# Reworked stage-0 schedule (layernorm, transposes, first value projections), start-up loads and memset, chunk split, and the final output tile

A Trainium2 kernel in raw Bass for eight cores, reviewed for correctness before it was run.

## The reference

~~~python
import numpy as np
import jax
import jax.numpy as jnp
def _softmax(x, axis=-1):
    return jax.nn.softmax(x, axis=axis)
def _gelu(x):
    return jax.nn.gelu(x, approximate=True)
def _silu(x):
    return jax.nn.silu(x)
def _sigmoid(x):
    return jax.nn.sigmoid(x)
def _layernorm(x, axis=-1, eps=1e-5):
    m = jnp.mean(x, axis=axis, keepdims=True)
    v = jnp.var(x, axis=axis, keepdims=True)
    return (x - m) / jnp.sqrt(v + eps)
def _scatter_add(tgt, idx, src, axis=0):
    return tgt.at[idx].add(src)
def _segment_sum(src, seg, n):
    return jax.ops.segment_sum(src, seg, n)
kernel_name = 'mk_recurrent_d1_jaxref_2048_9d3a5e'
def setup_inputs(seed: int = 0):
    np.random.seed(seed)
    _w = jnp.asarray
    def _L0_attn_setup():
        import jax, jax.numpy as jnp
        import numpy as np
        D_HEAD = 64
        WINDOW = 64
        ROPE_BASE = 10000.0
        def _rope(x):
            L, d = (x.shape[-2], x.shape[-1])
            half = d // 2
            inv_freq = 1.0 / ROPE_BASE ** (jnp.arange(half, dtype=jnp.float32) / half)
            ang = jnp.arange(L, dtype=jnp.float32)[:, None] * inv_freq
            cos, sin = (jnp.cos(ang), jnp.sin(ang))
            x1, x2 = (x[..., :half], x[..., half:])
            return jnp.concatenate([x1 * cos - x2 * sin, x1 * sin + x2 * cos], axis=-1)
        key = jax.random.key(seed)
        ks = jax.random.split(key, 4)
        B, L, D, H = (4, 2048, 2048, 2048)
        nh = H // D_HEAD
        S = 16
        u = jax.random.normal(ks[0], (B, L, D), jnp.float32)
        Wqkv = jax.random.normal(ks[1], (3 * H, D), jnp.float32) / np.sqrt(D)
        bqkv = jnp.zeros((3 * H,), jnp.float32)
        Wo = jax.random.normal(ks[2], (D, H), jnp.float32) / np.sqrt(H)
        bo = jnp.zeros((D,), jnp.float32)
        sinks = jax.random.normal(ks[3], (nh, S, D_HEAD), jnp.float32) / np.sqrt(D_HEAD)
        return {'u': u, 'Wqkv': Wqkv, 'bqkv': bqkv, 'Wo': Wo, 'bo': bo, 'sinks': sinks}
    _L0_attn_in = _L0_attn_setup()
    def _L0_ffn_setup():
        import jax, jax.numpy as jnp
        import numpy as np
        HIDDEN = 2048
        INTER = 8192
        BATCH, LOCAL_SEQ = (2, 4096)
        key = jax.random.key(seed)
        k1, k2, k3 = jax.random.split(key, 3)
        h_shard = jax.random.normal(k1, (BATCH, LOCAL_SEQ, HIDDEN), dtype=jnp.float32)
        w_gate_up = jax.random.normal(k2, (2 * INTER, HIDDEN), dtype=jnp.float32) * 0.02
        w_down = jax.random.normal(k3, (HIDDEN, INTER), dtype=jnp.float32) * 0.02
        return {'h_shard': h_shard, 'w_gate_up': w_gate_up, 'w_down': w_down}
    _L0_ffn_in = _L0_ffn_setup()
    _d = {
        "L0_attn_u": _L0_attn_in["u"],
        "L0_attn_Wqkv": _L0_attn_in["Wqkv"],
        "L0_attn_bqkv": _L0_attn_in["bqkv"],
        "L0_attn_Wo": _L0_attn_in["Wo"],
        "L0_attn_bo": _L0_attn_in["bo"],
        "L0_attn_sinks": _L0_attn_in["sinks"],
        "L0_ffn_w_gate_up": _L0_ffn_in["w_gate_up"],
        "L0_ffn_w_down": _L0_ffn_in["w_down"],
    }
    _x0 = _d["L0_attn_u"]
    _d["L0_attn_u"] = jax.random.normal(jax.random.fold_in(jax.random.key(seed), 1), (2, 4096, 2048), dtype=_x0.dtype)
    del _x0
    return _d
def reference(L0_attn_u, L0_attn_Wqkv, L0_attn_bqkv, L0_attn_Wo, L0_attn_bo, L0_attn_sinks, L0_ffn_w_gate_up, L0_ffn_w_down):
    def _L0_attn_ref(u, Wqkv, bqkv, Wo, bo, sinks):
        import jax, jax.numpy as jnp
        import numpy as np
        D_HEAD = 64
        WINDOW = 64
        ROPE_BASE = 10000.0
        def _rope(x):
            L, d = (x.shape[-2], x.shape[-1])
            half = d // 2
            inv_freq = 1.0 / ROPE_BASE ** (jnp.arange(half, dtype=jnp.float32) / half)
            ang = jnp.arange(L, dtype=jnp.float32)[:, None] * inv_freq
            cos, sin = (jnp.cos(ang), jnp.sin(ang))
            x1, x2 = (x[..., :half], x[..., half:])
            return jnp.concatenate([x1 * cos - x2 * sin, x1 * sin + x2 * cos], axis=-1)
        B, L, D = u.shape
        d, w = (D_HEAD, WINDOW)
        nh, S, _ = sinks.shape
        scale = 1.0 / np.sqrt(d)
        qkv = u @ Wqkv.T + bqkv
        q, k, v = jnp.split(qkv, 3, axis=-1)
        heads = lambda x: x.reshape(B, L, nh, d).transpose(0, 2, 1, 3)
        q, k, v = (heads(q), heads(k), heads(v))
        q, k = (_rope(q), _rope(k))
        nb = L // w
        Qb = q.reshape(B, nh, nb, w, d)
        Kb = k.reshape(B, nh, nb, w, d)
        Vb = v.reshape(B, nh, nb, w, d)
        blk = jnp.arange(nb)[:, None] + jnp.arange(-1, 2)[None, :]
        valid = (blk >= 0) & (blk < nb)
        blkc = jnp.clip(blk, 0, nb - 1)
        Kband = Kb[:, :, blkc].reshape(B, nh, nb, 3 * w, d)
        Vband = Vb[:, :, blkc].reshape(B, nh, nb, 3 * w, d)
        qpos = (jnp.arange(nb) * w)[:, None] + jnp.arange(w)
        kpos = ((blkc * w)[..., None] + jnp.arange(w)).reshape(nb, 3 * w)
        vmask = jnp.broadcast_to(valid[:, :, None], (nb, 3, w)).reshape(nb, 3 * w)
        mask = vmask[:, None, :] & (jnp.abs(qpos[:, :, None] - kpos[:, None, :]) <= w)
        s_band = jnp.einsum('bhnqd,bhnkd->bhnqk', Qb, Kband) * scale
        s_band = jnp.where(mask, s_band, -jnp.inf)
        s_sink = jnp.einsum('bhnqd,hsd->bhnqs', Qb, sinks) * scale
        p = jax.nn.softmax(jnp.concatenate([s_sink, s_band], axis=-1), axis=-1)
        O = jnp.einsum('bhnqs,hsd->bhnqd', p[..., :S], sinks) + jnp.einsum('bhnqk,bhnkd->bhnqd', p[..., S:], Vband)
        y = O.reshape(B, nh, L, d).transpose(0, 2, 1, 3).reshape(B, L, nh * d)
        return y @ Wo.T + bo
    def _L0_ffn_ref(h_shard, w_gate_up, w_down):
        import jax, jax.numpy as jnp
        import numpy as np
        HIDDEN = 2048
        INTER = 8192
        BATCH, LOCAL_SEQ = (2, 4096)
        batch, local_seq, hidden = h_shard.shape
        gate_up = jnp.einsum('bsh,oh->bso', h_shard, w_gate_up)
        gate, up = jnp.split(gate_up, 2, axis=-1)
        h = jax.nn.silu(gate) * up
        out = jnp.einsum('bsi,hi->bsh', h, w_down)
        return out
    x = L0_attn_u
    xn = _layernorm(x, axis=-1)
    s = _L0_attn_ref(xn, L0_attn_Wqkv, L0_attn_bqkv, L0_attn_Wo, L0_attn_bo, L0_attn_sinks)
    g = _silu(_L0_ffn_ref(xn, L0_ffn_w_gate_up, L0_ffn_w_down))
    x = x + s * g
    return x
~~~

## The kernel before

This version passed the check below.

~~~python
import numpy as np
from contextlib import ExitStack
import concourse.bass as bass
import concourse.mybir as mybir
from concourse.bass_utils import run_bass_kernel_spmd
F32 = mybir.dt.float32
BF16 = mybir.dt.bfloat16
AF = mybir.ActivationFunctionType
OP = mybir.AluOpType
B, L, D = 2, 4096, 2048
NCORE = 8
TOK = 1024
HALO = 64
EXT = TOK + 2 * HALO
NT = EXT // 128
DH, NH, NS = 64, 32, 16
NG = 8
NCH = 64
NEG = -1.0e30
BIG = 3.0e38
SW = 208
NSLOT_RING = 6
LO_CH = 23
CHUNKS = [2, 4, 2, 2, 2, 2, 2, 2, 5, 41]
NPT = 128
LAG = 5
def chunk_base(st):
    return sum(CHUNKS[:st])
def stage_units(st):
    out = []
    ch = list(range(chunk_base(st), chunk_base(st + 1)))
    halves = [(kind, c) for c in ch for kind in ("g", "u")]
    def half_chunk():
        if halves:
            kind, c = halves.pop(0)
            out.extend([(kind, c, 0), (kind, c, 1)])
    if st == 0:
        out.extend([("s", 0, 0), ("n", 0, 0), ("s", 0, 1), ("t", 0, 0), ("n", 0, 1), ("v", 0, 0),
                    ("t", 0, 1), ("v", 0, 1), ("s", 0, 2), ("n", 0, 2), ("v", 1, 0), ("v", 1, 1),
                    ("t", 0, 2), ("s", 0, 3), ("n", 0, 3), ("s", 0, 4), ("v", 0, 2), ("v", 1, 2),
                    ("t", 0, 3), ("n", 0, 4), ("s", 0, 5)])
        for tt in range(3, NT):
            out.append(("v", 0, tt))
            out.extend([(k, 0, tt + d) for k, d in (("t", 1), ("n", 2), ("s", 3)) if tt + d < NT])
            out.append(("v", 1, tt))
        out.extend([("g", 0, 0), ("g", 0, 1), ("u", 0, 0), ("u", 0, 1)])
        for i in range(2):
            out.extend([("q", st, i), ("q", st, i + 2)])
        for i in range(3):
            out.extend([("k", st, i), ("k", st, i + 3)])
        del halves[0:2]
    elif st < NG:
        for i in range(2):
            out.extend([("q", st, i), ("q", st, i + 2)])
            half_chunk()
        for i in range(3):
            out.extend([("k", st, i), ("k", st, i + 3)])
            half_chunk()
        if st >= 2:
            out.extend([("v", st, tt) for tt in range(NT)])
    while halves:
        half_chunk()
    return out
WEIGHT = {"s": 0, "n": 0, "t": 0, "q": 8, "k": 6, "v": 4, "g": 8, "u": 8}
NST = len(CHUNKS)
def steps_of(st):
    if st < 1 or st > NG:
        return 0, 0
    return 16 * (st - 1), 16 * st + (LAG if st == NG else 0)
def steps_after(st, k):
    lo, hi = steps_of(st)
    us = stage_units(st)
    w = [0 if i < 2 else WEIGHT[u[0]] for i, u in enumerate(us)]
    tot, before = sum(w), sum(w[:k])
    return range(lo + before * (hi - lo) // tot, lo + (before + w[k]) * (hi - lo) // tot)
def unit_table():
    idx = {}
    for st in range(NST):
        for u in stage_units(st):
            if u[0] not in "snt":
                idx[u] = len(idx)
    return idx
UNIT = unit_table()
NU = len(UNIT)
def slot_list():
    slots, end = [], []
    for st in range(NST):
        for kind, x, i in stage_units(st):
            if kind in "snt":
                continue
            if kind == "v":
                use = [("v", x, 0), ("v", x, 1)]
            elif kind == "q":
                use = [("q", x, i // 2)]
            elif kind == "k":
                use = [("k", x, i // 3)]
            else:
                use = [(kind, x, 0)]
            for w in use:
                if w not in slots:
                    slots.append(w)
                    end.append(0)
                end[slots.index(w)] = UNIT[(kind, x, i)] + 1
    for oc in range(16):
        for s in range(4):
            slots.append(("d", oc, s))
            end.append(NU + 10 * oc + 2 * s + 2)
        slots.append(("o", oc, 0))
        end.append(NU + 10 * oc + 10)
    return slots, end
SLOTS, SLOT_END = slot_list()
SLOT = {s: i for i, s in enumerate(SLOTS)}
NSLOT = len(SLOTS)
def buffer_of(i):
    return (i, 1) if i < 2 else (2 + (i - 2) % NSLOT_RING, (i - 2) // NSLOT_RING + 1)
Q_RANGE = [(0, 512), (512, 512)]
K_RANGE = [(0, 384), (384, 384), (768, 384)]
def build_program():
    nc = bass.Bass("TRN2", target_bir_lowering=False)
    def din(name, shape):
        return nc.dram_tensor(name, shape, F32, kind="ExternalInput").ap()
    d_u = din("u_ext", [EXT, D])
    d_ut = din("u_t", [16, 128, TOK])
    d_w = din("w_slots", [NSLOT, 128, 2048])
    d_bqk = din("b_qk", [128, 32])
    d_vb = din("v_bias", [NG, 256])
    d_bo = din("bo_pc", [128, 16])
    d_snk_t = din("sinks_t", [128, 16 * NS])
    d_snk_n = din("sinks_n", [16, NG * 256])
    d_cos = din("cos_t", [128, EXT])
    d_sin = din("sin_t", [128, EXT])
    d_msk = din("masks", [128, 3 * SW])
    d_id = din("ident", [128, 128])
    d_out = nc.dram_tensor("out_t", [16, 128, TOK], F32, kind="ExternalOutput").ap()
    d_o = nc.dram_tensor("o_scr", [16, 128, TOK], BF16, kind="Internal").ap()
    d_snk_bf = nc.dram_tensor("snk_scr", [16, NG * 256], BF16, kind="Internal").ap()
    base = (nc.sbuf_base + 63) // 64 * 64
    top = [base]
    def sb(name, shape, dt, at=None):
        per = int(np.prod(shape[1:])) * (4 if dt == F32 else 2)
        off = top[0] if at is None else at[0]
        t = nc.alloc_sbuf_tensor_at(name, shape, dt, offset=off)
        (top if at is None else at)[0] = off + (per + 31) // 32 * 32
        return t
    bo_pc = sb("bo_sb", [128, 16], F32)
    b_qk = sb("bqk_sb", [128, 32], F32)
    id_bf = sb("id_bf", [128, 128], BF16)
    stats = [sb(f"stats{i}", [128, 4, 6], F32) for i in range(2)]
    mv = [sb(f"mv{i}", [128, 2], F32) for i in range(2)]
    rstd = [sb(f"rstd{i}", [128, 1], F32) for i in range(2)]
    one = sb("one", [128, 1], F32)
    rt = sb("rt", [128, 1], F32)
    var = [sb(f"var{i}", [128, 1], F32) for i in range(2)]
    sq = [sb(f"sq{i}", [128, 1], F32) for i in range(2)]
    nmr = [sb(f"nmr{i}", [128, 1], F32) for i in range(2)]
    n2 = [sb(f"n2_{i}", [128, 2], F32) for i in range(2)]
    rs = [sb(f"rs{i}", [128, 2], F32) for i in range(4)]
    rc = [sb(f"rc{i}", [128, 2], F32) for i in range(2)]
    ring = [sb(f"w{i}", [128, 2048], BF16) for i in range(NSLOT_RING)]
    tg = [sb(f"tg{i}", [128, 512], F32) for i in range(2)]
    hg_at = top[0]
    hg = [sb(f"hg{i}", [128, 512], F32) for i in range(2)]
    xn_at = top[0]
    xn = sb("xn", [128, 16, EXT], BF16)
    lo_at = top[0]
    h_lo = sb("h_lo", [128, LO_CH, TOK], BF16)
    hi_at = top[0]
    h_hi = sb("h_hi", [128, NCH - LO_CH, TOK], BF16)
    rest_at = top[0]
    def hid(c):
        return h_lo[:, c, :] if c < LO_CH else h_hi[:, c - LO_CH, :]
    at = [lo_at]
    u_tok = [sb(f"u_tok{i}", [128, D], F32, at) for i in range(4)]
    xn_tok = [sb(f"xn_tok{i}", [128, D], BF16, at) for i in range(2)]
    assert at[0] <= hi_at
    at = [hi_at]
    q_pad = [sb(f"q_pad{i}", [128, 2, 16, 128], BF16, at) for i in range(2)]
    k_c = [sb(f"k_c{i}", [128, 2, NT, 128 + NS], BF16, at) for i in range(2)]
    v_t = [sb(f"v_t{i}", [128, NT, 256], BF16, at) for i in range(2)]
    v_lo = [sb(f"v_lo{i}", [128, NT, 256], BF16, at) for i in range(2)]
    early_at = [at[0] - NT * 512, at[0]]
    v_up = [sb(f"v_up{i}", [128, NT, 256], BF16, at) for i in range(2)]
    early = [nc.alloc_sbuf_tensor_at(f"early{i}", [128, 2048], BF16, offset=o)
             for i, o in enumerate(early_at)]
    x1s = [sb(f"x1s{i}", [128, 512], F32, at) for i in range(2)]
    tA = sb("tA", [128, 512], F32, at)
    tB = sb("tB", [128, 512], F32, at)
    tC = sb("tC", [128, 512], F32, at)
    xr = [sb(f"xr{i}", [128, 2, 512], BF16, at) for i in range(2)]
    cos_t = sb("cos_sb", [128, EXT], F32, at)
    sin_t = sb("sin_sb", [128, EXT], F32, at)
    sm = [sb(f"sm{i}", [128, 2 * SW], F32, at) for i in range(2)]
    p_bf = [sb(f"p{i}", [128, 2 * SW], BF16, at) for i in range(4)]
    pt_sb = [sb(f"pt{i}", [128, 512], BF16, at) for i in range(2)]
    o_buf = [sb(f"o_buf{i}", [128, TOK], BF16, at) for i in range(2)]
    vb = [sb(f"vb{i}", [128, 256], F32, at) for i in range(2)]
    snk_t = sb("snk_t", [128, 16 * NS], BF16, at)
    msk = sb("msk", [128, 3 * SW], BF16, at)
    att_end = at[0]
    assert att_end <= nc.sbuf_usable_end, (att_end, nc.sbuf_usable_end)
    buffers = early + ring
    at = [xn_at]
    o_sb = sb("o_sb", [128, 16, TOK], BF16, at)
    ob_x = [sb(f"ob{i}", [128, 512], F32, at) for i in range(2)]
    assert at[0] <= lo_at
    at = [hg_at]
    ob = [sb(f"ob{i + 2}", [128, 512], F32, at) for i in range(2)] + ob_x
    at = [rest_at]
    ut = [sb(f"ut{i}", [128, 512], F32, at) for i in range(4)]
    assert at[0] <= nc.sbuf_usable_end
    with ExitStack() as es:
        eg = es.enter_context
        def ps(name, shape, dt):
            return eg(nc.psum_tensor(name, shape, dt))
        bank = [ps(f"bank{i}", [128, 512], F32) for i in range(4)]
        with ExitStack() as ln:
            ps_tr = [ln.enter_context(nc.psum_tensor(f"ps_tr{i}", [128, 8, 128], BF16))
                     for i in range(4)]
        ps_s = [ps(f"ps_s{i}", [128, 512], F32) for i in range(2)]
        ps_t = ps("ps_t", [128, 1024], BF16)
        ps_o = ps("ps_o", [128, 512], F32)
        def sem(name):
            return eg(nc.semaphore(name))
        s_id = sem("s_id")
        s_u = [sem(f"s_u{i}") for i in range(4)]
        s_st = sem("s_st")
        s_one = sem("s_one")
        s_var = sem("s_var")
        s_sq = sem("s_sq")
        s_xn = sem("s_xn")
        s_tr = sem("s_tr")
        s_x0 = sem("s_x0")
        s_x1 = sem("s_x1")
        s_w = [sem(f"s_w{i}") for i in range(2 + NSLOT_RING)]
        s_mm = sem("s_mm")
        s_free = [sem(f"s_free{i}") for i in range(4)]
        s_tab = sem("s_tab")
        s_vb = [sem(f"s_vb{i}") for i in range(2)]
        s_snk = sem("s_snk")
        s_sk = sem("s_sk")
        s_z = sem("s_z")
        s_rope = sem("s_rope")
        s_rel = [sem(f"s_rel{i}") for i in range(2)]
        s_tg = sem("s_tg")
        s_sc = sem("s_sc")
        s_mx = sem("s_mx")
        s_ex = sem("s_ex")
        s_nm = sem("s_nm")
        s_tp = sem("s_tp")
        s_pt = sem("s_pt")
        s_av = sem("s_av")
        s_oe = sem("s_oe")
        s_vs = [sem(f"s_vs{i}") for i in range(2)]
        s_os = [sem(f"s_os{i}") for i in range(2)]
        s_ol = [sem(f"s_ol{i}") for i in range(4)]
        s_ut = [sem(f"s_ut{i}") for i in range(4)]
        s_gs = sem("s_gs")
        s_pr = sem("s_pr")
        s_ob = sem("s_ob")
        s_out = [sem(f"s_out{i}") for i in range(4)]
        block = eg(nc.Block())
        def n_ranges(r, p):
            return (r + 2 - p) // 2
        @block.sync
        def _(s):
            for tt in range(NT):
                if 2 <= tt <= 5:
                    s.wait_ge(s_w[tt - 2], 16)
                if tt >= 4:
                    s.wait_ge(s_xn, tt - 3)
                s.dma_start(out=u_tok[tt % 4][:],
                            in_=d_u[tt * 128:(tt + 1) * 128, :]).then_inc(s_u[tt % 4], 16)
                if tt < 2:
                    s.dma_start(out=vb[tt][:], in_=d_vb[tt:tt + 1, :].broadcast_to([128, 256])
                                ).then_inc(s_vb[tt], 16)
            s.dma_start(out=b_qk[:], in_=d_bqk).then_inc(s_tab, 16)
            s.dma_start(out=cos_t[:], in_=d_cos).then_inc(s_tab, 16)
            s.dma_start(out=sin_t[:], in_=d_sin).then_inc(s_tab, 16)
            s.dma_start(out=bo_pc[:], in_=d_bo).then_inc(s_tab, 16)
            s.wait_ge(s_snk, 48)
            def value_halves(g):
                n = UNIT[("v", g, NT - 1)]
                s.wait_ge(s_free[n % 4], n // 4 + 1)
                if g >= 2:
                    s.wait_ge(s_av, 16 * (g - 1))
                snk = d_snk_bf[:, g * 256:(g + 1) * 256].rearrange("p (o f) -> p o f", o=1)
                snk = snk.broadcast_to([16, NT, 256])
                s.dma_start(out=v_lo[g % 2][16:80], in_=v_t[g % 2][0:64]).then_inc(s_vs[g % 2], 16)
                s.dma_start(out=v_lo[g % 2][0:16], in_=snk).then_inc(s_vs[g % 2], 16)
                s.dma_start(out=v_up[g % 2][0:64], in_=v_t[g % 2][64:128]).then_inc(s_vs[g % 2], 16)
                s.dma_start(out=v_up[g % 2][64:80], in_=snk).then_inc(s_vs[g % 2], 16)
            value_halves(0)
            value_halves(1)
            s.wait_ge(s_z, 1)
            for g in range(NG):
                if g >= 2:
                    s.wait_ge(s_sc, 16 * (g - 1))
                for i in range(5):
                    r = 5 * g + i
                    s.wait_ge(s_rope, r + 1)
                    off, ln = Q_RANGE[i] if i < 2 else K_RANGE[i - 2]
                    for x in range(2):
                        for h in range(4):
                            row = 64 * (h % 2) + 32 * x
                            src = xr[r % 2][32 * h:32 * h + 32, x, 0:ln]
                            if i < 2:
                                col = 64 * (h % 2)
                                dst = q_pad[g % 2][row:row + 32, h // 2, 8 * i:8 * i + 8, col:col + 64]
                                src = src.rearrange("p (b q) -> p b q", q=64)
                            else:
                                dst = k_c[g % 2][row:row + 32, h // 2, 3 * i - 6:3 * i - 3, 0:128]
                                src = src.rearrange("p (b q) -> p b q", q=128)
                            s.dma_start(out=dst, in_=src).then_inc(s_rel[r % 2], 16)
                if g >= 2:
                    value_halves(g)
                if g >= 1 and g + 1 < NG:
                    gn = g + 1
                    n = UNIT[("v", gn - 2, NT - 1)]
                    s.wait_ge(s_free[n % 4], n // 4 + 1)
                    s.dma_start(out=vb[gn % 2][:], in_=d_vb[gn:gn + 1, :].broadcast_to([128, 256])
                                ).then_inc(s_vb[gn % 2], 16)
            s.wait_ge(s_os[0], 128)
            s.wait_ge(s_os[1], 128)
            for m in range(4):
                s.dma_start(out=ut[m][:], in_=d_ut[m // 2, :, (m % 2) * 512:(m % 2) * 512 + 512]
                            ).then_inc(s_ut[m], 16)
            s.wait_ge(s_mm, NU)
            for i in range(4):
                s.dma_start(out=o_sb[:, 4 * i:4 * i + 4, :],
                            in_=d_o[4 * i:4 * i + 4].rearrange("a p t -> p a t")).then_inc(s_ol[i], 16)
            for m in range(32):
                s.wait_ge(s_ob, m + 1)
                s.dma_start(out=d_out[m // 2, :, (m % 2) * 512:(m % 2) * 512 + 512],
                            in_=ob[m % 4][:]).then_inc(s_out[m % 4], 16)
                if m + 4 < 32:
                    n = m + 4
                    s.dma_start(out=ut[m % 4][:],
                                in_=d_ut[n // 2, :, (n % 2) * 512:(n % 2) * 512 + 512]
                                ).then_inc(s_ut[m % 4], 16)
            for i in range(4):
                s.wait_ge(s_out[i], 128)
        @block.gpsimd
        def _(g):
            g.dma_start(out=id_bf[:], in_=d_id).then_inc(s_id, 16)
            for i in range(4):
                g.dma_start(out=buffers[i][:], in_=d_w[i]).then_inc(s_w[i], 16)
            g.dma_start(out=d_snk_bf, in_=d_snk_n).then_inc(s_snk, 16)
            g.dma_start(out=snk_t[:], in_=d_snk_t).then_inc(s_snk, 16)
            g.dma_start(out=msk[:], in_=d_msk).then_inc(s_snk, 16)
            g.wait_ge(s_u[6 % 4], 32)
            for i in range(4, NSLOT):
                b, held = buffer_of(i)
                if held > 1:
                    g.wait_ge(s_mm, SLOT_END[i - NSLOT_RING])
                g.dma_start(out=buffers[b][:], in_=d_w[i]).then_inc(s_w[b], 16)
        @block.tensor
        def _(t):
            t.wait_ge(s_id, 16)
            def weights(kind, x, part):
                i = SLOT[(kind, x, part)]
                b, held = buffer_of(i)
                t.wait_ge(s_w[b], 16 * held)
                return buffers[b]
            def held(kind, x, part):
                return buffers[buffer_of(SLOT[(kind, x, part)])[0]]
            def bank_of(n):
                if n >= 4:
                    t.wait_ge(s_free[n % 4], n // 4)
                return bank[n % 4]
            def values(x, tt):
                p = bank_of(UNIT[("v", x, tt)])
                for kc in range(16):
                    if kc % 8 == 0:
                        w = (weights if tt == 0 else held)("v", x, kc // 8)
                        if x == 0:
                            t.wait_ge(s_x1 if kc else s_x0, tt + 1)
                    ins = t.matmul(p[:, 0:256], xn[:, kc, tt * 128:(tt + 1) * 128],
                                   w[:, (kc % 8) * 256:(kc % 8 + 1) * 256],
                                   start=(kc == 0), stop=(kc == 15))
                ins.then_inc(s_mm, 1)
            def project(w, p, lo, ln):
                for kc in range(16):
                    ins = t.matmul(p[:, 0:ln], w[:, kc * 128:(kc + 1) * 128],
                                   xn[:, kc, lo:lo + ln], start=(kc == 0), stop=(kc == 15))
                ins.then_inc(s_mm, 1)
            def scores(j):
                g, pp, qt = j // 16, j // 8 % 2, j % 8
                if j % 16 == 0:
                    t.wait_ge(s_sk, 2 * (g + 1))
                    for p in range(2):
                        t.wait_ge(s_rel[p], 128 * n_ranges(5 * g + 4, p))
                if j >= 2:
                    t.wait_ge(s_mx, j - 1)
                q = [q_pad[g % 2][:, pp, 2 * qt + b, :] for b in range(2)]
                rows = k_c[g % 2][:, pp, :, :].rearrange("p t k -> p (t k)")
                key = [rows[:, qt * 144 + 64 * b:qt * 144 + 64 * b + SW] for b in range(2)]
                ps = ps_s[j % 2]
                t.matmul(ps[:, 0:SW], q[0], key[0], start=True, stop=True)
                t.matmul(ps[:, SW:2 * SW], q[1], key[1], start=True, stop=True).then_inc(s_sc, 1)
            def transposes(j):
                t.wait_ge(s_nm, j + 1)
                if j >= 1:
                    t.wait_ge(s_pt, j)
                p = p_bf[j % 4]
                for n, col in enumerate((0, 128, 208, 288)):
                    ins = t.transpose(ps_t[:, n * 128:(n + 1) * 128], p[:, col:col + 128], id_bf[:])
                ins.then_inc(s_tp, 1)
            def weighted(j):
                g, pp, qt = j // 16, j // 8 % 2, j % 8
                if j % 16 == 0:
                    n = UNIT[("v", g, NT - 1)]
                    t.wait_ge(s_free[n % 4], n // 4 + 1)
                    t.wait_ge(s_vs[g % 2], 64 * (g // 2 + 1))
                t.wait_ge(s_pt, j + 1)
                if j >= 2 and j % 2 == 0:
                    t.wait_ge(s_oe, j)
                pt = pt_sb[j % 2]
                f = slice(pp * 128, (pp + 1) * 128)
                o = [ps_o[:, (2 * (j % 2) + b) * 128:(2 * (j % 2) + b + 1) * 128] for b in range(2)]
                t.matmul(o[0], v_t[g % 2][:, qt, f], pt[:, 0:128], start=True, stop=False)
                t.matmul(o[0], v_lo[g % 2][0:80, qt + 1, f], pt[0:80, 128:256], start=False, stop=True)
                t.matmul(o[1], v_up[g % 2][0:80, qt, f], pt[0:80, 256:384], start=True, stop=False)
                t.matmul(o[1], v_t[g % 2][:, qt + 1, f], pt[:, 384:512], start=False,
                         stop=True).then_inc(s_av, 1)
            for st in range(NST):
                for k, (kind, x, i) in enumerate(stage_units(st)):
                    if kind in "sn":
                        continue
                    if kind == "t":
                        t.wait_ge(s_xn, i + 1)
                        for hb in range(2):
                            m = 2 * i + hb
                            if i >= 2:
                                t.wait_ge(s_x0 if hb == 0 else s_x1, i - 1)
                            for kc in range(8):
                                col = (hb * 8 + kc) * 128
                                ins = t.transpose(ps_tr[m % 4][:, kc, :],
                                                  xn_tok[i % 2][:, col:col + 128], id_bf[:])
                            ins.then_inc(s_tr, 1)
                        continue
                    n = UNIT[(kind, x, i)]
                    if kind == "v":
                        values(x, i)
                    elif kind == "q":
                        w = (weights if i % 2 == 0 else held)("q", x, i // 2)
                        off, ln = Q_RANGE[i % 2]
                        project(w, bank_of(n), HALO + off, ln)
                    elif kind == "k":
                        w = (weights if i % 3 == 0 else held)("k", x, i // 3)
                        off, ln = K_RANGE[i % 3]
                        project(w, bank_of(n), off, ln)
                    else:
                        w = (weights if i == 0 else held)(kind, x, 0)
                        project(w, bank_of(n), HALO + 512 * i, 512)
                    for j in steps_after(st, k):
                        if j == 0:
                            t.wait_ge(s_snk, 48)
                            t.wait_ge(s_z, 1)
                        if j < NPT:
                            scores(j)
                        if 4 <= j < NPT + 4:
                            transposes(j - 4)
                        if 5 <= j < NPT + 5:
                            weighted(j - 5)
            for oc in range(16):
                n = NU + 4 * oc
                pg = [bank_of(n), bank_of(n + 1)]
                for s in range(4):
                    w = weights("d", oc, s)
                    for hf in range(2):
                        for ic in range(16):
                            if oc == 0 and s * 16 + ic == NCH - 1:
                                n = UNIT[("u", NCH - 1, hf)]
                                t.wait_ge(s_free[n % 4], n // 4 + 1)
                            ins = t.matmul(pg[hf][:], w[:, ic * 128:(ic + 1) * 128],
                                           hid(s * 16 + ic)[:, hf * 512:(hf + 1) * 512],
                                           start=(s == 0 and ic == 0), stop=(s == 3 and ic == 15))
                        ins.then_inc(s_mm, 1)
                w = weights("o", oc, 0)
                for hf in range(2):
                    p = bank_of(NU + 4 * oc + 2 + hf)
                    for kc in range(16):
                        if oc == 0 and hf == 0 and kc % 4 == 0:
                            t.wait_ge(s_ol[kc // 4], 16)
                        ins = t.matmul(p[:], w[:, kc * 128:(kc + 1) * 128],
                                       o_sb[:, kc, hf * 512:(hf + 1) * 512],
                                       start=(kc == 0), stop=(kc == 15))
                    ins.then_inc(s_mm, 1)
        @block.vector
        def _(v):
            v.memset(one[:], 1.0).then_inc(s_one, 1)
            v.memset(q_pad[0][:], 0.0)
            v.memset(q_pad[1][:], 0.0).then_inc(s_z, 1)
            def statistics(tt):
                v.wait_ge(s_u[tt % 4], 16 * (tt // 4 + 1))
                if tt >= 2:
                    v.wait_ge(s_xn, tt - 1)
                for n in range(4):
                    v.bn_stats(stats[tt % 2][:, n, :], u_tok[tt % 4][:, n * 512:(n + 1) * 512])
                v.drain()
                v.bn_aggr(mv[tt % 2][:], stats[tt % 2][:].rearrange("p a b -> p (a b)"))
                v.drain()
                v.tensor_scalar_add(var[tt % 2][:], mv[tt % 2][:, 1:2], 1e-5).then_inc(s_var, 1)
            def reciprocal_deviation(tt):
                v.wait_ge(s_sq, tt + 1)
                v.reciprocal(rstd[tt % 2][:], sq[tt % 2][:])
                v.drain()
                v.tensor_scalar(nmr[tt % 2][:], mv[tt % 2][:, 0:1], rstd[tt % 2][:], -1.0,
                                OP.mult, OP.mult).then_inc(s_st, 1)
            def first_half(tt):
                v.wait_ge(s_tr, 2 * tt + 1)
                v.tensor_copy(xn[:, 0:8, tt * 128:(tt + 1) * 128],
                              ps_tr[(2 * tt) % 4][:]).then_inc(s_x0, 1)
            def evict_values(x, tt):
                n = UNIT[("v", x, tt)]
                v.wait_ge(s_mm, n + 1)
                if tt == 0:
                    v.wait_ge(s_vb[x % 2], 16 * (x // 2 + 1))
                    if x >= 2:
                        v.wait_ge(s_av, 16 * (x - 1))
                v.tensor_tensor(v_t[x % 2][:, tt, :], bank[n % 4][:, 0:256], vb[x % 2][:],
                                OP.add).then_inc(s_free[n % 4], 1)
            def rotate(kind, x, i):
                parts = 2 if kind == "q" else 3
                off, ln = (Q_RANGE if kind == "q" else K_RANGE)[i % parts]
                lo = off + HALO if kind == "q" else off
                r = 5 * x + (i % parts) + (0 if kind == "q" else 2)
                n, n1 = UNIT[(kind, x, i)], UNIT[(kind, x, i - parts)]
                col = 4 * x + (1 if kind == "q" else 3)
                cs, sn, x1 = cos_t[:, lo:lo + ln], sin_t[:, lo:lo + ln], x1s[r % 2][:, 0:ln]
                p, b2 = bank[n % 4][:, 0:ln], b_qk[:, col:col + 1]
                v.wait_ge(s_mm, n + 1)
                v.drain()
                v.scalar_tensor_tensor(tB[:, 0:ln], p, b2, sn, OP.add, OP.mult)
                v.scalar_tensor_tensor(tC[:, 0:ln], p, b2, cs, OP.add, OP.mult).then_inc(s_free[n % 4], 1)
                v.wait_ge(s_free[n1 % 4], n1 // 4 + 1)
                v.tensor_tensor(tA[:, 0:ln], x1, cs, OP.mult)
                v.tensor_tensor(x1, x1, sn, OP.mult)
                if r >= 2:
                    v.wait_ge(s_rel[r % 2], 128 * (r // 2))
                v.drain()
                v.tensor_tensor(xr[r % 2][:, 0, 0:ln], tA[:, 0:ln], tB[:, 0:ln], OP.subtract)
                v.tensor_tensor(xr[r % 2][:, 1, 0:ln], x1, tC[:, 0:ln], OP.add).then_inc(s_rope, 1)
            def gate(x, i):
                n = UNIT[("g", x, i)]
                v.wait_ge(s_tg, 2 * x + i + 1)
                v.scalar_tensor_tensor(hg[i][:], tg[i][:], 1.0, bank[n % 4][:],
                                       OP.add, OP.mult).then_inc(s_free[n % 4], 1)
            def hidden(x, i, silu):
                n = UNIT[("u", x, i)]
                v.wait_ge(s_mm, n + 1)
                if x == LO_CH and i == 0:
                    v.wait_ge(s_os[0], 128)
                    v.wait_ge(s_os[1], 128)
                dst = hid(x)[:, i * 512:(i + 1) * 512]
                if silu:
                    m = UNIT[("g", x, i)]
                    v.wait_ge(s_free[m % 4], m // 4 + 1)
                    v.tensor_tensor(dst, tg[i][:], bank[n % 4][:], OP.mult).then_inc(s_free[n % 4], 1)
                else:
                    v.drain()
                    v.scalar_tensor_tensor(dst, hg[i][:], 0.5, bank[n % 4][:],
                                           OP.mult, OP.mult).then_inc(s_free[n % 4], 1)
            def maxima(j):
                v.wait_ge(s_sc, j + 1)
                if j >= 2:
                    v.wait_ge(s_ex, j - 1)
                qt = j % 8
                if j == 0:
                    v.wait_ge(s_snk, 48)
                m0 = 0 if qt == 0 else SW
                m1 = 2 * SW if qt == 7 else SW
                v.tensor_tensor_reduce(sm[j % 2][:, 0:SW], ps_s[j % 2][:, 0:SW], msk[:, m0:m0 + SW],
                                       -0.125, BIG, OP.add, OP.min, n2[j % 2][:, 0:1])
                v.tensor_tensor_reduce(sm[j % 2][:, SW:2 * SW], ps_s[j % 2][:, SW:2 * SW],
                                       msk[:, m1:m1 + SW],
                                       -0.125, BIG, OP.add, OP.min, n2[j % 2][:, 1:2]).then_inc(s_mx, 1)
            def normalise(j):
                v.wait_ge(s_ex, j + 1)
                v.reciprocal(rc[j % 2][:], rs[j % 4][:])
                v.drain()
                p = p_bf[j % 4]
                v.tensor_scalar_mul(p[:, 0:SW], p[:, 0:SW], rc[j % 2][:, 0:1])
                v.tensor_scalar_mul(p[:, SW:2 * SW], p[:, SW:2 * SW], rc[j % 2][:, 1:2]).then_inc(s_nm, 1)
            tables = False
            for st in range(NST):
                for k, (kind, x, i) in enumerate(stage_units(st)):
                    for j in steps_after(st, k):
                        if j < NPT:
                            maxima(j)
                        if 2 <= j < NPT + 2:
                            normalise(j - 2)
                    if kind == "s":
                        statistics(i)
                        reciprocal_deviation(i)
                    elif kind == "t":
                        first_half(i)
                    elif kind == "v":
                        evict_values(x, i)
                    elif kind == "q" and i >= 2 or kind == "k" and i >= 3:
                        if not tables:
                            v.wait_ge(s_tab, 64)
                            tables = True
                        rotate(kind, x, i)
                    elif kind == "g" and st <= NG:
                        gate(x, i)
                    elif kind == "u":
                        hidden(x, i, st > NG)
            for m in range(32):
                oc, hf = m // 2, m % 2
                n = NU + 4 * oc + 2 + hf
                v.wait_ge(s_mm, NU + 10 * oc + 9 + hf)
                v.wait_ge(s_gs, m + 1)
                if m >= 4:
                    v.wait_ge(s_out[m % 4], 16 * (m // 4))
                v.scalar_tensor_tensor(ob[m % 4][:], bank[n % 4][:], bo_pc[:, oc:oc + 1], tg[hf][:],
                                       OP.add, OP.mult).then_inc(s_free[n % 4], 1)
                v.wait_ge(s_ut[m % 4], 16 * (m // 4 + 1))
                v.drain()
                v.tensor_tensor(ob[m % 4][:], ob[m % 4][:], ut[m % 4][:], OP.add).then_inc(s_ob, 1)
        @block.scalar
        def _(sc):
            def deviation(tt):
                sc.wait_ge(s_var, tt + 1)
                sc.activation(sq[tt % 2][:], var[tt % 2][:], AF.Sqrt).then_inc(s_sq, 1)
            def normal(tt):
                sc.wait_ge(s_st, tt + 1)
                if tt >= 2:
                    sc.wait_ge(s_tr, 2 * (tt - 1))
                sc.activation(xn_tok[tt % 2][:], u_tok[tt % 4][:], AF.Identity,
                              bias=nmr[tt % 2][:], scale=rstd[tt % 2][:]).then_inc(s_xn, 1)
            def second_half(tt):
                sc.wait_ge(s_tr, 2 * tt + 2)
                sc.activation(xn[:, 8:16, tt * 128:(tt + 1) * 128], ps_tr[(2 * tt + 1) % 4][:],
                              AF.Copy).then_inc(s_x1, 1)
            def first_features(kind, x, i):
                parts = 2 if kind == "q" else 3
                off, ln = (Q_RANGE if kind == "q" else K_RANGE)[i]
                n = UNIT[(kind, x, i)]
                col = 4 * x + (0 if kind == "q" else 2)
                sc.wait_ge(s_mm, n + 1)
                r = 5 * x + i + (0 if kind == "q" else 2)
                if r >= 2:
                    sc.wait_ge(s_rope, r - 1)
                sc.activation(x1s[r % 2][:, 0:ln], bank[n % 4][:, 0:ln], AF.Identity,
                              bias=b_qk[:, col:col + 1]).then_inc(s_free[n % 4], 1)
            def gate(x, i, silu):
                n = UNIT[("g", x, i)]
                sc.wait_ge(s_mm, n + 1)
                if x >= 1:
                    m = UNIT[("u", x - 1, i)]
                    sc.wait_ge(s_free[m % 4], m // 4 + 1)
                if silu:
                    sc.activation(tg[i][:], bank[n % 4][:], AF.Silu).then_inc(s_free[n % 4], 1)
                else:
                    sc.activation(tg[i][:], bank[n % 4][:], AF.Tanh, scale=0.5).then_inc(s_tg, 1)
            def place_sinks(g):
                if g == 0:
                    sc.wait_ge(s_snk, 48)
                if g >= 2:
                    sc.wait_ge(s_sc, 16 * (g - 1))
                for pp in range(2):
                    c = 2 * g + pp
                    snk = snk_t[:, c * NS:(c + 1) * NS].rearrange("p (o s) -> p o s", o=1)
                    sc.activation(k_c[g % 2][:, pp, :, 128:128 + NS], snk.broadcast_to([128, NT, NS]),
                                  AF.Copy).then_inc(s_sk, 1)
            def exponentials(j):
                sc.wait_ge(s_mx, j + 1)
                if j >= 4:
                    sc.wait_ge(s_tp, j - 3)
                for hh in range(2):
                    cols = slice(hh * SW, (hh + 1) * SW)
                    ins = sc.activation(p_bf[j % 4][:, cols], sm[j % 2][:, cols], AF.Exp,
                                        bias=n2[j % 2][:, hh:hh + 1], scale=-1.0,
                                        accum_out=rs[j % 4][:, hh:hh + 1])
                ins.then_inc(s_ex, 1)
            def evict_transposes(j):
                sc.wait_ge(s_tp, j + 1)
                if j >= 2:
                    sc.wait_ge(s_av, j - 1)
                sc.activation(pt_sb[j % 2][:], ps_t[:, 0:512], AF.Copy).then_inc(s_pt, 1)
            def evict_weighted(j):
                c, qt = j // 8, j % 8
                sc.wait_ge(s_av, j + 1)
                if qt == 1 and c >= 2:
                    sc.wait_ge(s_os[c % 2], 16 * (c // 2))
                for hh in range(2):
                    rows = slice(64 * hh, 64 * hh + 64)
                    src = ps_o[rows, :].rearrange("p (b h q) -> p b h q", h=2, q=64)[:, :, hh, :]
                    dst = o_buf[c % 2][rows, (qt - 1) * 128:(qt + 1) * 128].rearrange("p (b q) -> p b q", q=64)
                    sc.activation(dst, src, AF.Copy).then_inc(s_oe, 1)
                if qt == 7:
                    sc.wait_ge(s_oe, j + 1)
                    sc.dma_start(out=d_o[c], in_=o_buf[c % 2][:]).then_inc(s_os[c % 2], 16)
            sc.wait_ge(s_one, 1)
            sc.activation(rt[:], one[:], AF.Sqrt)
            tables = False
            for st in range(NST):
                for k, (kind, x, i) in enumerate(stage_units(st)):
                    if kind == "s":
                        deviation(i)
                    elif kind == "n":
                        normal(i)
                    elif kind == "t":
                        second_half(i)
                    elif kind == "q" and i < 2 or kind == "k" and i < 3:
                        if not tables:
                            sc.wait_ge(s_tab, 64)
                            tables = True
                        first_features(kind, x, i)
                        if kind == "k" and i == 0:
                            place_sinks(x)
                    elif kind == "g":
                        gate(x, i, st > NG)
                    for j in steps_after(st, k):
                        if 1 <= j < NPT + 1:
                            exponentials(j - 1)
                        if 4 <= j < NPT + 4:
                            evict_transposes(j - 4)
                        if 5 <= j < NPT + 5 and j % 2 == 0:
                            evict_weighted(j - 5)
            for m in range(32):
                oc, hf = m // 2, m % 2
                n = NU + 4 * oc + hf
                sc.wait_ge(s_mm, NU + 10 * oc + 7 + hf)
                if m >= 2:
                    q = NU + 4 * (oc - 1) + 2 + hf
                    sc.wait_ge(s_free[q % 4], q // 4 + 1)
                sc.activation(tg[hf][:], bank[n % 4][:], AF.Silu).then_inc(s_free[n % 4], 1)
                sc.drain().then_inc(s_gs, 1)
    mybir.codegen_inst_isa_subclasses(nc)
    return nc
def _prep_inputs(L0_attn_u, L0_attn_Wqkv, L0_attn_bqkv, L0_attn_Wo, L0_attn_bo,
                 L0_attn_sinks, L0_ffn_w_gate_up, L0_ffn_w_down):
    f = np.float32
    u = np.ascontiguousarray(L0_attn_u, dtype=f)
    Wqkv = np.asarray(L0_attn_Wqkv, dtype=f)
    bqkv = np.asarray(L0_attn_bqkv, dtype=f)
    Wo = np.asarray(L0_attn_Wo, dtype=f)
    bo = np.asarray(L0_attn_bo, dtype=f)
    sinks = np.asarray(L0_attn_sinks, dtype=f)
    Wgu = np.asarray(L0_ffn_w_gate_up, dtype=f)
    Wd = np.asarray(L0_ffn_w_down, dtype=f)
    def rows_of(g, x):
        return np.concatenate([np.arange(64 * h + 32 * x, 64 * h + 32 * x + 32)
                               for h in range(4 * g, 4 * g + 4)])
    def stationary(W):
        return W.reshape(128, 16, 128).transpose(2, 1, 0).reshape(128, 2048)
    w_slots = np.empty((NSLOT, 128, 2048), f)
    for n, (kind, x, part) in enumerate(SLOTS):
        if kind == "v":
            W = Wqkv[4096 + 256 * x:4096 + 256 * (x + 1), 1024 * part:1024 * (part + 1)]
            w_slots[n] = W.reshape(256, 8, 128).transpose(2, 1, 0).reshape(128, 2048)
        elif kind in ("q", "k"):
            w_slots[n] = stationary(Wqkv[(0 if kind == "q" else 2048) + rows_of(x, part)])
        elif kind in ("g", "u"):
            lo = (0 if kind == "g" else 8192) + 128 * x
            w_slots[n] = stationary(Wgu[lo:lo + 128])
        elif kind == "d":
            w_slots[n] = stationary(Wd[128 * x:128 * (x + 1), 2048 * part:2048 * (part + 1)])
        else:
            w_slots[n] = stationary(Wo[128 * x:128 * (x + 1)])
    b_qk = np.empty((128, 32), f)
    for g in range(NG):
        for x in range(2):
            b_qk[:, 4 * g + x] = bqkv[rows_of(g, x)]
            b_qk[:, 4 * g + 2 + x] = bqkv[2048 + rows_of(g, x)]
    v_bias = np.ascontiguousarray(bqkv[4096:].reshape(NG, 256))
    bo_pc = np.ascontiguousarray(bo.reshape(16, 128).T)
    sinks_t = np.empty((128, 16 * NS), f)
    sinks_n = np.ascontiguousarray(sinks.transpose(1, 0, 2).reshape(NS, NH * DH))
    for c in range(16):
        for hh in range(2):
            sk = sinks[2 * c + hh]
            sinks_t[64 * hh:64 * hh + 64, c * NS:(c + 1) * NS] = sk.T
    ident = np.eye(128, dtype=f)
    _lg = f(np.log(10000.0))
    _ex = (np.arange(32, dtype=f) / f(32)).astype(f)
    inv32 = (f(1.0) / np.exp((_ex * _lg).astype(f).astype(np.float64)).astype(f)).astype(f)
    in_maps = []
    for c in range(NCORE):
        b, q4 = c // 4, c % 4
        start = q4 * TOK
        u_ext = np.zeros((EXT, D), f)
        lo, hi = max(0, start - HALO), min(L, start + TOK + HALO)
        u_ext[lo - (start - HALO):hi - (start - HALO)] = u[b, lo:hi]
        u_t = np.ascontiguousarray(u[b, start:start + TOK].T).reshape(16, 128, TOK)
        pos = np.clip(start - HALO + np.arange(EXT), 0, L - 1)
        ang = (inv32[:, None] * pos.astype(f)).astype(f).astype(np.float64)
        cos_t = np.ascontiguousarray(np.tile(np.cos(ang).astype(f), (4, 1)))
        sin_t = np.ascontiguousarray(np.tile(np.sin(ang).astype(f), (4, 1)))
        ii, jj = np.arange(64)[:, None], np.arange(192)[None, :]
        mid = np.where((jj >= ii) & (jj <= ii + 128), 0.0, NEG).astype(f)
        first, last = mid.copy(), mid.copy()
        if q4 == 0:
            first[:, 0:64] = NEG
        if q4 == 3:
            last[:, 128:192] = NEG
        gap = np.zeros((64, 64 + NS), f)
        masks = np.tile(np.concatenate([np.concatenate([m[:, :64], gap, m[:, 128:]], axis=1)
                                        for m in (first, mid, last)], axis=1), (2, 1))
        in_maps.append(dict(
            u_ext=u_ext, u_t=u_t, w_slots=w_slots, b_qk=b_qk, v_bias=v_bias, bo_pc=bo_pc,
            sinks_t=sinks_t, sinks_n=sinks_n, cos_t=cos_t, sin_t=sin_t,
            masks=np.ascontiguousarray(masks), ident=ident))
    return in_maps
def kernel(L0_attn_u, L0_attn_Wqkv, L0_attn_bqkv, L0_attn_Wo, L0_attn_bo,
           L0_attn_sinks, L0_ffn_w_gate_up, L0_ffn_w_down):
    in_maps = _prep_inputs(L0_attn_u, L0_attn_Wqkv, L0_attn_bqkv, L0_attn_Wo,
                           L0_attn_bo, L0_attn_sinks, L0_ffn_w_gate_up,
                           L0_ffn_w_down)
    nc = build_program()
    res = run_bass_kernel_spmd(nc, in_maps, core_ids=list(range(NCORE)))
    out = np.empty((B, L, D), np.float32)
    for c in range(NCORE):
        b, q4 = c // 4, c % 4
        out[b, q4 * TOK:(q4 + 1) * TOK] = res.results[c]["out_t"].reshape(D, TOK).T
    return out
~~~

## The change

The revision shortens start-up and tail. Stage 0 gets a hand-written interleaving of statistics, normalisation, transposes and the first two value groups, with the first gate/up chunk moved behind the q/k projections and `CHUNKS` rebalanced. The token loads no longer wait for the weight loads, while the value biases, sink tables, mask and second `q_pad` memset move later, off the critical start. The last output tile is computed and stored as two 256-column halves, so that the first half's epilogue and store overlap the second half's matmuls.

~~~diff
--- before.py
+++ after.py
@@ -20,9 +20,9 @@
 BIG = 3.0e38
 SW = 208
 NSLOT_RING = 6
 LO_CH = 23
-CHUNKS = [2, 4, 2, 2, 2, 2, 2, 2, 5, 41]
+CHUNKS = [1, 4, 2, 2, 2, 2, 2, 2, 6, 41]
 NPT = 128
 LAG = 5
 def chunk_base(st):
     return sum(CHUNKS[:st])
@@ -34,22 +34,16 @@
         if halves:
             kind, c = halves.pop(0)
             out.extend([(kind, c, 0), (kind, c, 1)])
     if st == 0:
-        out.extend([("s", 0, 0), ("n", 0, 0), ("s", 0, 1), ("t", 0, 0), ("n", 0, 1), ("v", 0, 0),
-                    ("t", 0, 1), ("v", 0, 1), ("s", 0, 2), ("n", 0, 2), ("v", 1, 0), ("v", 1, 1),
-                    ("t", 0, 2), ("s", 0, 3), ("n", 0, 3), ("s", 0, 4), ("v", 0, 2), ("v", 1, 2),
-                    ("t", 0, 3), ("n", 0, 4), ("s", 0, 5)])
-        for tt in range(3, NT):
-            out.append(("v", 0, tt))
-            out.extend([(k, 0, tt + d) for k, d in (("t", 1), ("n", 2), ("s", 3)) if tt + d < NT])
-            out.append(("v", 1, tt))
-        out.extend([("g", 0, 0), ("g", 0, 1), ("u", 0, 0), ("u", 0, 1)])
+        order = ("s0 s1 n0 n1 s2 t0 t1 n2 s3 v00 v01 n3 t2 t3 s4 n4 v02 v03 s5 n5 v10 t4 v11 s6 "
+                 "n6 v12 v13 t5 s7 v14 n7 v04 t6 s8 v15 v05 t7 v06 v16 n8 v07 t8 v17 v08 v18")
+        for w in order.split():
+            out.append(("v", int(w[1]), int(w[2])) if w[0] == "v" else (w[0], 0, int(w[1])))
         for i in range(2):
             out.extend([("q", st, i), ("q", st, i + 2)])
         for i in range(3):
             out.extend([("k", st, i), ("k", st, i + 3)])
-        del halves[0:2]
     elif st < NG:
         for i in range(2):
             out.extend([("q", st, i), ("q", st, i + 2)])
             half_chunk()
@@ -263,17 +257,16 @@
             return (r + 2 - p) // 2
         @block.sync
         def _(s):
             for tt in range(NT):
-                if 2 <= tt <= 5:
-                    s.wait_ge(s_w[tt - 2], 16)
                 if tt >= 4:
                     s.wait_ge(s_xn, tt - 3)
                 s.dma_start(out=u_tok[tt % 4][:],
                             in_=d_u[tt * 128:(tt + 1) * 128, :]).then_inc(s_u[tt % 4], 16)
-                if tt < 2:
-                    s.dma_start(out=vb[tt][:], in_=d_vb[tt:tt + 1, :].broadcast_to([128, 256])
-                                ).then_inc(s_vb[tt], 16)
+                if tt in (2, 4):
+                    x = tt // 2 - 1
+                    s.dma_start(out=vb[x][:], in_=d_vb[x:x + 1, :].broadcast_to([128, 256])
+                                ).then_inc(s_vb[x], 16)
             s.dma_start(out=b_qk[:], in_=d_bqk).then_inc(s_tab, 16)
             s.dma_start(out=cos_t[:], in_=d_cos).then_inc(s_tab, 16)
             s.dma_start(out=sin_t[:], in_=d_sin).then_inc(s_tab, 16)
             s.dma_start(out=bo_pc[:], in_=d_bo).then_inc(s_tab, 16)
@@ -329,31 +322,38 @@
                 s.dma_start(out=o_sb[:, 4 * i:4 * i + 4, :],
                             in_=d_o[4 * i:4 * i + 4].rearrange("a p t -> p a t")).then_inc(s_ol[i], 16)
             for m in range(32):
                 s.wait_ge(s_ob, m + 1)
-                s.dma_start(out=d_out[m // 2, :, (m % 2) * 512:(m % 2) * 512 + 512],
-                            in_=ob[m % 4][:]).then_inc(s_out[m % 4], 16)
+                if m < 31:
+                    s.dma_start(out=d_out[m // 2, :, (m % 2) * 512:(m % 2) * 512 + 512],
+                                in_=ob[m % 4][:]).then_inc(s_out[m % 4], 16)
+                else:
+                    s.dma_start(out=d_out[15, :, 512:768], in_=ob[3][:, 0:256]).then_inc(s_out[3], 16)
+                    s.wait_ge(s_ob, 33)
+                    s.dma_start(out=d_out[15, :, 768:1024], in_=ob[3][:, 256:512]).then_inc(s_out[0], 16)
                 if m + 4 < 32:
                     n = m + 4
                     s.dma_start(out=ut[m % 4][:],
                                 in_=d_ut[n // 2, :, (n % 2) * 512:(n % 2) * 512 + 512]
                                 ).then_inc(s_ut[m % 4], 16)
-            for i in range(4):
+            s.wait_ge(s_out[0], 144)
+            for i in range(1, 4):
                 s.wait_ge(s_out[i], 128)
         @block.gpsimd
         def _(g):
             g.dma_start(out=id_bf[:], in_=d_id).then_inc(s_id, 16)
             for i in range(4):
                 g.dma_start(out=buffers[i][:], in_=d_w[i]).then_inc(s_w[i], 16)
-            g.dma_start(out=d_snk_bf, in_=d_snk_n).then_inc(s_snk, 16)
-            g.dma_start(out=snk_t[:], in_=d_snk_t).then_inc(s_snk, 16)
-            g.dma_start(out=msk[:], in_=d_msk).then_inc(s_snk, 16)
             g.wait_ge(s_u[6 % 4], 32)
             for i in range(4, NSLOT):
                 b, held = buffer_of(i)
                 if held > 1:
                     g.wait_ge(s_mm, SLOT_END[i - NSLOT_RING])
                 g.dma_start(out=buffers[b][:], in_=d_w[i]).then_inc(s_w[b], 16)
+                if i == 7:
+                    g.dma_start(out=d_snk_bf, in_=d_snk_n).then_inc(s_snk, 16)
+                    g.dma_start(out=snk_t[:], in_=d_snk_t).then_inc(s_snk, 16)
+                    g.dma_start(out=msk[:], in_=d_msk).then_inc(s_snk, 16)
         @block.tensor
         def _(t):
             t.wait_ge(s_id, 16)
             def weights(kind, x, part):
@@ -478,20 +478,21 @@
                         ins.then_inc(s_mm, 1)
                 w = weights("o", oc, 0)
                 for hf in range(2):
                     p = bank_of(NU + 4 * oc + 2 + hf)
-                    for kc in range(16):
-                        if oc == 0 and hf == 0 and kc % 4 == 0:
-                            t.wait_ge(s_ol[kc // 4], 16)
-                        ins = t.matmul(p[:], w[:, kc * 128:(kc + 1) * 128],
-                                       o_sb[:, kc, hf * 512:(hf + 1) * 512],
-                                       start=(kc == 0), stop=(kc == 15))
-                    ins.then_inc(s_mm, 1)
+                    for part in range(2 if (oc, hf) == (15, 1) else 1):
+                        ln = 256 if (oc, hf) == (15, 1) else 512
+                        for kc in range(16):
+                            if oc == 0 and hf == 0 and kc % 4 == 0:
+                                t.wait_ge(s_ol[kc // 4], 16)
+                            ins = t.matmul((ps_o if part else p)[:, 0:ln], w[:, kc * 128:(kc + 1) * 128],
+                                           o_sb[:, kc, hf * 512 + part * 256:hf * 512 + part * 256 + ln],
+                                           start=(kc == 0), stop=(kc == 15))
+                        ins.then_inc(s_mm, 1)
         @block.vector
         def _(v):
             v.memset(one[:], 1.0).then_inc(s_one, 1)
             v.memset(q_pad[0][:], 0.0)
-            v.memset(q_pad[1][:], 0.0).then_inc(s_z, 1)
             def statistics(tt):
                 v.wait_ge(s_u[tt % 4], 16 * (tt // 4 + 1))
                 if tt >= 2:
                     v.wait_ge(s_xn, tt - 1)
@@ -598,27 +599,35 @@
                     elif kind == "v":
                         evict_values(x, i)
                     elif kind == "q" and i >= 2 or kind == "k" and i >= 3:
                         if not tables:
+                            v.memset(q_pad[1][:], 0.0).then_inc(s_z, 1)
                             v.wait_ge(s_tab, 64)
                             tables = True
                         rotate(kind, x, i)
                     elif kind == "g" and st <= NG:
                         gate(x, i)
                     elif kind == "u":
                         hidden(x, i, st > NG)
+            def output(m, part, psum, done):
+                oc, hf = m // 2, m % 2
+                cols = slice(256 * part, 512) if m < 31 else slice(256 * part, 256 * part + 256)
+                width = cols.stop - cols.start
+                v.wait_ge(s_mm, done)
+                v.scalar_tensor_tensor(ob[m % 4][:, cols], psum[:, 0:width], bo_pc[:, oc:oc + 1],
+                                       tg[hf][:, cols], OP.add, OP.mult).then_inc(s_free[(NU + 4 * oc + 2 + hf) % 4], 1)
+                v.wait_ge(s_ut[m % 4], 16 * (m // 4 + 1))
+                v.drain()
+                v.tensor_tensor(ob[m % 4][:, cols], ob[m % 4][:, cols], ut[m % 4][:, cols],
+                                OP.add).then_inc(s_ob, 1)
             for m in range(32):
                 oc, hf = m // 2, m % 2
                 n = NU + 4 * oc + 2 + hf
-                v.wait_ge(s_mm, NU + 10 * oc + 9 + hf)
                 v.wait_ge(s_gs, m + 1)
                 if m >= 4:
                     v.wait_ge(s_out[m % 4], 16 * (m // 4))
-                v.scalar_tensor_tensor(ob[m % 4][:], bank[n % 4][:], bo_pc[:, oc:oc + 1], tg[hf][:],
-                                       OP.add, OP.mult).then_inc(s_free[n % 4], 1)
-                v.wait_ge(s_ut[m % 4], 16 * (m // 4 + 1))
-                v.drain()
-                v.tensor_tensor(ob[m % 4][:], ob[m % 4][:], ut[m % 4][:], OP.add).then_inc(s_ob, 1)
+                output(m, 0, bank[n % 4], NU + 10 * oc + 9 + hf)
+            output(31, 1, ps_o, NU + 161)
         @block.scalar
         def _(sc):
             def deviation(tt):
                 sc.wait_ge(s_var, tt + 1)
~~~

## The check

The check is the build for the chip, then a run in the instruction-level simulator with its race detector on. The run must end, and the outputs must be finite and agree with the reference within bounds. The ways it can end:

A. it passes
B. a data race: two accesses to the same memory (SBUF, PSUM or DRAM) that nothing orders, a PSUM bank conflict among them
C. a semaphore race: a wait that different increments can meet, or an increment or clear that is not ordered with a wait and can change what the wait sees
D. deadlock or hang: instructions wait on each other for ever, whether the build finds the cycle, the simulator stops, or the run times out
E. NaN or inf turns up in an output or on the way
F. wrong values: finite, but they differ from the reference by more than the check allows
G. a read of memory that was never written or still holds another tile's data, or an access out of bounds
H. the build refuses the kernel: no space, an operand or instruction that the hardware rules do not allow, or a check of the builder such as low-precision accumulation
I. the chip stops the program with an error

## The review, before the run

**Least trusted place: the new order string against the guard in `values`.** `values(x, tt)` waits for the transposed activations only under `if x == 0:` (`t.wait_ge(s_x1 if kc else s_x0, tt + 1)`). A group-1 unit is therefore safe only if an earlier wait on the tensor engine covers its tile, such as that of the same tile's group-0 unit. The old list always put `("v", 0, tt)` before `("v", 1, tt)`. The new string has `t5 s7 v14 n7 v04` and `s8 v15 v05`, so tiles 4 and 5 are inverted.

Stage-0 units on the tensor engine: v00=0, v01=1, v02=2, v03=3, v10=4, v11=5, v12=6, v13=7, v14=8, v04=9, v15=10, v05=11.

The furthest-reaching waits of the tensor engine on the vector and scalar engines' work when v14 starts:
- t5 waits `s_xn >= 6` and `s_x0`, `s_x1 >= 4`, which covers tiles 0 to 3 only.
- v00 to v03 wait `s_x0`, `s_x1` up to 4.
- `bank_of(8)` waits `s_free[0] >= 2`, met by the evictions of units 0 and 4.

None of these covers tile 4:
- Vector runs `s5, v10 eviction, first_half(4), v11 eviction`, so unit 4's eviction comes before `first_half(4)`.
- Scalar runs `normal(5)` and then `second_half(4)`, so `s_xn = 6` comes before that copy.

v14 thus reads `xn[:, kc, 512:640]` unordered against both the vector and the scalar write. The first wait for `s_x0 >= 5` on the tensor engine comes in v04, one unit too late.

v15 repeats the fault on tile 5. t6 and v04 reach only 5. `bank_of(10)` needs unit 6's eviction, which precedes `first_half(5)`. `normal(6)` precedes `second_half(5)`.

The engines are independent streams ordered only by semaphores (the Trainium skill, "Trainium Architecture — The Big Picture"). By timing the copies probably land first, since v11 to v13 and t5 lie between. Values would then look right, and the race detector would be what objects. If they land late, the read meets unwritten `xn`.

**Other checks**
- Order string: s, n, t and both v groups each appear for 0 to 8 exactly once. v16, v17 and v18 follow v06, v07 and v08.
- Deadlock in stage 0: walking vector, scalar and tensor together, every wait has an earlier producer. For example, S8 needs D8, behind `second_half(6)`, behind t6, which needs only N6 and tile-4 copies.
- `ps_tr` reuse: t waits `s_x0`/`s_x1 >= i-1`. Aliasing with `ps_s`, `ps_t` and `ps_o` is closed by v08 waiting for 9.
- `xn_tok`, `u_tok`, `rstd`, `nmr`: the `s_tr >= 2(tt-1)`, `s_xn >= tt-3` and `s_xn >= tt-1` guards still hold.
- `s_free`: moving four g/u units keeps bank numbers modulo 4. Each bank's increments stay chained through `bank_of`.
- Slots: q and k now occupy slots 4 to 7. g0 is slot 8, in buffer 2, gated by `SLOT_END[2]` = 18, the end of v18.
- Early buffers overlap `v_lo[1]` and `v_up[0]`. `value_halves(0)` waits for unit 16 (`s_free[0] >= 5`), after the last early-weight read.
- `s_snk`: three DMAs, 48, issued after slot 7, none of which waits on `s_mm`. All readers wait for 48.
- `s_z`: one increment, before the first `rotate`. Sync and tensor still wait for 1, and the `q_pad[0]` memset precedes it on the same engine.
- `vb`: loaded at tt 2 and 4, and still awaited in `evict_values`.
- `CHUNKS` sums to 64, and stage 9 still starts at chunk 23 = `LO_CH`, so the `s_os` wait still guards `h_hi`. Stage 8 still emits all 21 steps.
- Last tile: `s_mm` reaches NU+160 and NU+161, matching both `output` calls. `s_ob` reaches 33. `s_out[0]` reaches 8·16+16 = 144 and `s_out[3]` 128.
- `ps_o` reuse: the last scalar reads precede the `s_os` stores, and the tensor engine inherits that through `s_ol`.
- Half-tile slices agree across `ob`, `tg`, `ut`, PSUM and `d_out`. No new dtype or numeric change.

The tile-4 and tile-5 inversion stays open; no line closes it.

Chances: A 8%, B 82%, C 2%, D 2%, E 2%, F 1%, G 2%, H 1%, I 0%.

Forecast: B

## The result

The version failed with a data race.

~~~text
RaceCondition: Single-core race (core 0)
READ(xn_78) without proper synchronization with prior op WRITE(xn_78) which is DVE instruction #60, but this READ is only synchronized with DVE instructions through #59.
Prior Instruction I-13223 : DVE TensorCopy out=[dt.bfloat16@xn_78_set+512:[[18432, 128], [1152, 8], [1, 128]]] in=[dt.bfloat16@ps_tr0_set:[[1024, 128], [1, 1024]]]  update:S[s_x0]++1
Current Instruction I-1458 :  PE Matmult out=[dt.float32@bank0_set:[[512, 128], [1, 256]]] in=[dt.bfloat16@w0_68_set:[[2048, 128], [1, 256]], dt.bfloat16@xn_78_set+512:[[18432, 128], [1, 128]]] start_tensor_calc=True stop_tensor_calc=False tile_size=(128, 128) tile_position=(0, 0) 
~~~

## The repair

A later version passed the same check. Against the failing version:

~~~diff
--- before.py
+++ after.py
@@ -372,7 +372,7 @@
                 for kc in range(16):
                     if kc % 8 == 0:
                         w = (weights if tt == 0 else held)("v", x, kc // 8)
-                        if x == 0:
+                        if x < 2 and UNIT[("v", x, tt)] < UNIT[("v", 1 - x, tt)]:
                             t.wait_ge(s_x1 if kc else s_x0, tt + 1)
                     ins = t.matmul(p[:, 0:256], xn[:, kc, tt * 128:(tt + 1) * 128],
                                    w[:, (kc % 8) * 256:(kc % 8 + 1) * 256],
~~~

## Why

**The fault.** Groups 0 and 1 of the value projections read the same columns of `xn`, which the vector and scalar engines fill in `first_half` and `second_half`. In `values`, the only wait for those copies stands under `if x == 0:`. A group-1 unit therefore relied on a wait made earlier on the tensor engine, such as that of the group-0 unit of the same tile coming first. The old stage-0 list always kept that order. The new string contains `t5 s7 v14 n7 v04` and `s8 v15 v05`, so for tiles 4 and 5 group 1 runs first and reads without a wait.

**How the message arises.** Counting `v` entries in the new string, v14 is unit 8, which writes `bank[0]`. The tool's read has output `bank0`, input `xn` at offset 512 = 4·128, `start_tensor_calc=True` (so `kc == 0`), and weights `w0`. Slot 2, `("v", 1, 0)`, lies in `buffers[2]`, which is `ring[0]`, named `w0`. So the reader is v14's first matmul.

The writer takes `ps_tr0`, writes 8 rows at offset 512 and updates `s_x0`. That is `first_half(4)`, since (2·4) % 4 = 0.

The instruction numbers fit too. Count vector instructions from 1, leaving out waits and drains:
- 2 memsets;
- 6 `s` units (s0 to s5) of 8 each, making 48;
- 4 copies (t0 to t3);
- 5 evictions (v00 to v03, then v10).

That makes 59, with the v10 eviction as #59 and `first_half(4)` as #60. Before v14 the tensor engine waits in `bank_of(8)` for `s_free[0] >= 2`, met by the evictions of units 0 and 4. Unit 4 is v10. This wait orders v14 after #59 and stops one instruction short of the copy.

No other wait reaches it. t5 waits for `s_x0` and `s_x1` of only 4, and v03 also for 4. `s_xn >= 6` comes from `normal(5)`, which precedes `second_half(4)` on the scalar engine. The first wait for 5 is in v04, the next unit.

**Same hole elsewhere.** By the code, v14's `kc >= 8` matmuls are equally unordered against `second_half(4)`. v15 is unit 10 and waits for unit 6's eviction, which precedes `first_half(5)`; v04 and t6 wait only for 5. The tool stopped at the first race, so these are read from the code and not shown by a run.

**The repair.** One condition changes: `if x < 2 and UNIT[("v", x, tt)] < UNIT[("v", 1 - x, tt)]:`. The wait now goes to whichever of the two groups runs first on the tile. For tile 4, 8 < 9 puts the wait in v14; for tile 5, 10 < 11 puts it in v15. For the other tiles it stays in group 0.

The later unit of each pair may drop its wait, because it follows on the same engine and these counters only rise. `x < 2` keeps later groups out; they come after v08, which still waits for 9. This also keeps the `ps_tr` storage safe for its later owners.

This is a cure: it adds the missing semaphore wait before the read. It adds no deadlock, since t4 precedes v14 and t5 precedes v15 in tensor order and the repaired version passed.

The `CHUNKS` split, the load order, the moved memset, the `s_snk` loads and the split last tile are unchanged by the repair and have no part in the reported pair or its missing wait, so none of them caused the failure. The evidence does not settle whether the values would have been wrong in the failing version, because the race stopped it.

## On a chip

The fault is real on a chip as well: "Trainium Architecture — The Big Picture" says the engines run in parallel and are ordered only by semaphores, and the code has none between the two copies and v14. If a copy lands late, v14 multiplies old bytes of `xn`, giving silently wrong values for tile 4 of group 1 (and for tile 5 through v15). Whether it would lose that race in practice is not run.

## The review in hindsight

The review named the cause, the exact unit and the letter. The deciding step was to list the tensor engine's units with their numbers, then ask what each wait before v14 proves: "`bank_of(8)` waits `s_free[0] >= 2`, met by the evictions of units 0 and 4", with unit 4's eviction ahead of `first_half(4)` on the vector engine. The tool's "only synchronized with DVE instructions through #59" is that statement in numbers.

One remark was weaker than the rest: "By timing the copies probably land first, since v11 to v13 and t5 lie between." v11 to v13 themselves wait only for the evictions of units 1 to 3, so they may be finished while the tensor engine sits at t5 waiting for `s_xn >= 6`. After `normal(5)` raises it, `second_half(4)` and t5 can then start together, and apart from the `bank_of(8)` wait only t5's transposes and v14's first eight matmuls stand between that copy and its first reader. The margin on the scalar side may be thinner than the review says (not run). The forecast did not depend on it.

## What to carry to other kernels

When a schedule is reordered, look for waits placed under a condition such as "first group only": they assume an order that the new list may break. For each read, find the consumer that now runs first and check that it carries the wait. A wait on a neighbouring event, such as a bank being freed, covers at most the producer's instructions up to that event and what those had waited for; number both streams to see whether the needed write lies before or after it. Deriving the condition from the schedule table, as the repair does with `UNIT` for two consumers on one in-order engine, keeps the wait with whichever consumer comes first.
